# A change to a kernel

A Trainium2 kernel in raw Bass. Each change is traced through the code before it is run; then its result is given, and at the end why.

## The inputs

From the reference program:

~~~python
kernel_name = 'mk_gnn_ffn_d2_gnn_r32_0a91ad'
~~~

The reference program's inputs, by name, type and shape:

~~~text
x: float32 [3125, 256]
src: int32 [50000]
dst: int32 [50000]
edge_type_16: int32 [50000]
L0_gnn_W_self: float32 [3, 256, 256]
L0_gnn_W_neigh: float32 [3, 256, 256]
L0_gnn_bias: float32 [3, 256]
L0_ffn_gamma: float32 [256]
L0_ffn_beta: float32 [256]
L0_ffn_Wr: float32 [256, 8]
L0_ffn_br: float32 [8]
L0_ffn_W1: float32 [8, 256, 512]
L0_ffn_b1: float32 [8, 512]
L0_ffn_W2: float32 [8, 512, 256]
L0_ffn_b2: float32 [8, 256]
L1_gnn_relvectors: float32 [16, 256]
L1_gnn_w_ih: float32 [768, 256]
L1_gnn_w_hh: float32 [768, 256]
L1_gnn_b_ih: float32 [768]
L1_gnn_b_hh: float32 [768]
L1_ffn_gate_w: float32 [256, 16]
L1_ffn_gate_b: float32 [16]
L1_ffn_w1: float32 [16, 256, 512]
L1_ffn_b1: float32 [16, 512]
L1_ffn_w2: float32 [16, 512, 256]
L1_ffn_b2: float32 [16, 256]
L1_ffn_gamma: float32 [256]
L1_ffn_beta: float32 [256]
~~~

## The kernel

This version passes the check below. Parts that the changes do not touch are left out, as marked.

~~~python
from contextlib import ExitStack
import numpy as np
import concourse.bass as bass
from concourse import mybir
F32 = mybir.dt.float32
F16 = mybir.dt.float16
I32 = mybir.dt.int32
ALU = mybir.AluOpType
ACT = mybir.ActivationFunctionType
AX = mybir.AxisListType
P = 128
N_NODES = 3125
# ... lines 13 to 82 left out
def rows(t):
    return bass.ds(t * P, P)
def used_rows(t, whole=False):
    return slice(0, REL_ROW) if isinstance(t, int) and t == NT - 1 and not whole else slice(0, P)
def tile_of(a, t):
    return a[:, bass.ds(t, 1), :].rearrange("p a d -> p (a d)")
# ... lines 89 to 92 left out
def spare_word(a, i):
    return a[:].rearrange("p a n j -> p (a n j)").bitcast(I32)[:, i:i + 1]
def build_counts(nc, ins, cst, dr):
    with ExitStack() as ctx:
        sb = lambda n, s, d=F32: ctx.enter_context(nc.sbuf_tensor(n, s, d))
        sem = cst.semaphores.stage("graph_")
        pb = lambda n: ctx.enter_context(nc.psum_tensor(n, [P, BANK], F32))
        words = cst.counts[:].rearrange("p s n -> p (s n)").bitcast(I32)
# ... lines 101 to 108 left out
        late = cst.counts[:].bitcast(I32)
# ... lines 110 to 112 left out
        limit, limit_key = sb("limit", [P, WG], I32), sb("limit_key", [P, WG], I32)
# ... lines 114 to 116 left out
        block_no, block_i = sb("block_no", [P, WG]), sb("block_i", [P, WG], I32)
        inside, begin, begin_i = sb("inside", [P, WG]), sb("begin", [P, WG]), sb("begin_i", [P, WG], I32)
        key_row, key_place, key_rel, key_node = (sb(f"key_{n}", [P, NWIN], F16) for n in ("row", "place", "rel", "node"))
        missed, trips, trips_i = sb("missed", [P, 2]), sb("trips", [1, 3]), sb("trips_i", [1, 3], I32)
# ... lines 121 to 124 left out
        tail = sb("tail", [1, 2 * P], I32)
# ... lines 126 to 162 left out
        with nc.Block() as block:
# ... lines 164 to 179 left out
            def _(pool):
# ... lines 181 to 195 left out
                for g in range(WG):
                    pool.indirect_dma_start(rows_at[:, g, :], None, blocks, bass.IndirectOffsetOnAxis(
                        ap=block_i[:, g:g + 1], axis=0)).then_inc(rows_loaded[g], 16)
                for g in range(WG):
                    if g < 2:
                        pool.wait_ge(begin_ready, g + 1)
                    pool.indirect_dma_start(edges[:, g, :], None, dr.packed, bass.IndirectOffsetOnAxis(
                        ap=begin_i[:, g:g + 1], axis=0)).then_inc(edges_loaded[g], 16)
# ... lines 204 to 222 left out
            def _(dve):
# ... lines 224 to 259 left out
                def unpack(lo, hi, n):
                    a, s, r, k = (x[:, 0:hi - lo] for x in spare)
                    e = ps_edges[:, 0:hi - lo].bitcast(I32)
# ... lines 263 to 286 left out
                def step(it, b):
                    dve.wait_ge(bank_done, it * BANKS + BANKS)
                    def one_hot(out, numbers, keys, n):
                        mine = keys[:, bass.ds(it * WSTEP, WSTEP)].rearrange("p (a j) -> p a j", a=BANKS)
# ... lines 291 to 325 left out
                edge, node, tile_no, rel, row, u, low_u, key, node_key, tile_off = (x.bitcast(F32) for x in words_of[0:10])
# ... lines 327 to 332 left out
                def slow_step(block, t, c, k):
                    nc.vector.tensor_copy(edge, edge_at[:, bass.ds(block, 1)])
                    dve.drain()
                    e = edge.bitcast(I32)
# ... lines 337 to 341 left out
                    for to, of in ((node, f_node), (tile_no, f_tile), (rel, f_rel), (row, f_row)):
# ... lines 343 to 353 left out
                    nc.vector.tensor_tensor(u, edge_no[:, bass.ds(block, 1)], u, ALU.subtract)
                    nc.vector.tensor_tensor(node_key, node, node_at[here, bass.ds(t, 1)], ALU.subtract)
                    nc.vector.tensor_tensor(key, tile_no, place_at[here, bass.ds(c, 1)], ALU.subtract)
# ... lines 357 to 374 left out
                    nc.vector.tensor_tensor(node_key, node_key, far_at[here, bass.ds(c, 1)], ALU.add)
                    dve.drain()
                    nc.vector.tensor_scalar(is_cell, cell_no[here, :], key, None, ALU.is_equal)
                    nc.vector.tensor_scalar(is_cell_row, cell_no[here, 0:P], row, None, ALU.is_equal)
# ... lines 379 to 381 left out
                    to = cst.counts[:, bass.ds(c * SLOW_S, SLOW_S), bass.ds(t * SLOW_N, SLOW_N)]
                    nc.vector.tensor_tensor(to, ps[0][:, 0:SLOW_S * SLOW_N].rearrange("p (s n) -> p s n", n=SLOW_N), to, ALU.add)
                    dve.drain()
                    to = cst.counts[REST_ROWS, NT - 1, bass.ds(t * SLOW_N, SLOW_N)]
# ... lines 386 to 388 left out
                dve.sem_inc(slow_finished, 1)
# ... lines 390 to 398 left out
            def _(pe):
                pe.sem_inc(bank_done, BANKS * 2)
# ... lines 401 to 468 left out
            def _(act):
                act.dma_start(raw[:, 2], ins["edge_type_16"].rearrange("(p e) -> p e", p=EROWS)).then_inc(edge_loaded, 16)
                nc.scalar.preload_act_table(ACT.Copy)
                act.sem_inc(moved, BANKS * 2)
                def step(it, b):
                    for a in range(BANKS):
                        act.wait_ge(bank_done, (it + 2) * BANKS + a + 1)
                        nc.scalar.copy(cst.counts[:, :, bass.ds((it * BANKS + a) * SUB * WIN, SUB * WIN)].rearrange("p s (j n) -> p s j n", j=SUB),
# ... lines 477 to 500 left out
def project(nc, ins, cst, dr, layer, source, parts):
    norm = layer == 0
    with ExitStack() as ctx:
        tag = f"proj{layer}_"
        sb = lambda n, s, d=F32: ctx.enter_context(nc.sbuf_tensor(tag + n, s, d))
# ... lines 506 to 524 left out
        with nc.Block() as block:
# ... lines 526 to 624 left out
            def _(pool):
                def step(k, b):
# ... lines 627 to 629 left out
                    nc.gpsimd.tensor_tensor(parts[live, bass.ds(t, 1), D:2 * D].rearrange("p a d -> p (a d)"),
                                            rest[b][live, :], cst.lo_scale[live, :], ALU.mult).then_inc(lo_ready, 1)
                tile_loop(pool, step)
def aggregate(nc, ins, cst, dr, tag, parts, target, relu=False, residual=None, relations=False, mixture=None,
              next_layer=None):
    with ExitStack() as ctx:
        sb = lambda n, s, d=F32: ctx.enter_context(nc.sbuf_tensor(tag + n, s, d))
# ... lines 637 to 658 left out
        with nc.Block() as block:
            @block.sync
            def _(sp):
# ... lines 662 to 681 left out
                if mixture is not None:
                    sp.dma_start(weights[:], router.rearrange("(k p) e -> p k e", p=P)).then_inc(w_loaded, 16)
                    for to, row in ((bias, router_bias), (scale, gamma), (shift, beta)):
                        sp.dma_start(to[:], row.partition_broadcast(P)).then_inc(w_loaded, 16)
# ... lines 686 to 693 left out
            def _(pe):
# ... lines 695 to 707 left out
                def step(k, b):
# ... lines 709 to 711 left out
                    for s in range(NT):
                        last = nc.tensor.matmul(ps[b][:], cst.counts[:, s, bass.ds(t * P, P)],
# ... lines 714 to 744 left out
            def _(dve):
                def token(u, b, stores):
# ... lines 747 to 759 left out
                def step(k, b):
# ... lines 761 to 774 left out
                    last = nc.vector.scalar_tensor_tensor(out[b][:], total[b][:], cst.inv_deg[:, bass.ds(t, 1)], own[b][:],
# ... lines 776 to 787 left out
                    if not early(t - 1):
                        token(t - 1, 1 - b, k - 1 + b)
# ... lines 790 to 795 left out
                if mixture is not None:
                    dve.sem_inc(logit_ready, 2)
                loop(dve, step)
                if mixture is not None:
                    token(NT - 1, (NT - 1) % 2, uses((NT - 1) % 2) - 1)
                    for u in (NT - 3, NT - 2, NT - 1):
                        keep_logit(u, u % 2)
def score_rows(nc, cst, dr, tag, x, stats, E, router, router_bias, tokens, logit, beta):
    with ExitStack() as ctx:
        sb = lambda n, s, d=F32: ctx.enter_context(nc.sbuf_tensor(tag + n, s, d))
# ... lines 806 to 818 left out
        with nc.Block() as block:
# ... lines 820 to 861 left out
            def _(dve):
                dve.sem_inc(logit_ready, 2)
# ... lines 864 to 870 left out
                def step(k, b):
# ... lines 872 to 875 left out
                    nc.vector.tensor_scalar(xn[b][:], tile_of(x, t), stats[:, bass.ds(t, 1), 0], inv[:, bass.ds(t, 1)],
# ... lines 877 to 890 left out
def route(nc, cst, dr, tag, E, logit, plan, expert_weights):
    with ExitStack() as ctx:
        sb = lambda n, s, d=F32: ctx.enter_context(nc.sbuf_tensor(tag + n, s, d))
        sem = cst.semaphores.stage(tag)
        pb = lambda n, s: ctx.enter_context(nc.psum_tensor(tag + n, s, F32))
        MT = plan.token.shape[1]
# ... lines 897 to 903 left out
        chosen = [sb(f"chosen{c}", [P, NT, E]) for c in range(2)]
# ... lines 905 to 909 left out
        tiles_i = sb("tiles_i", [P, E], I32)
# ... lines 911 to 915 left out
        slot_part = [[sb(f"slot_part{c}_{i}", [P, NT], I32) for i in range(2)] for c in range(2)]
# ... lines 917 to 928 left out
        with nc.Block() as block:
# ... lines 930 to 954 left out
            def _(dve):
                dve.wait_ge(consts, 1)
                wide = lambda a: a.unsqueeze(2).to_broadcast([P, NT, E])
                for c in range(2):
# ... lines 959 to 966 left out
                    nc.vector.tensor_tensor(chosen[c][:], key[:], wide(least[:]), ALU.is_equal)
                    dve.drain()
                    if c == 0:
                        nc.vector.scalar_tensor_tensor(logit[:], chosen[c][:], -3e38, logit[:], ALU.mult, ALU.add)
                        dve.drain()
                nc.vector.tensor_tensor(either[:], chosen[0][:], chosen[1][:], ALU.add).then_inc(picked, 1)
# ... lines 973 to 988 left out
                nc.vector.tensor_copy(plan.bounds[:, :, 1], ends[0:1, :])
                nc.vector.tensor_tensor(base[:], ends[:], tiles[:], ALU.subtract)
                dve.drain()
                nc.vector.tensor_copy(plan.bounds[:, :, 0], base[0:1, :])
# ... lines 993 to 1002 left out
                for c in range(2):
                    nc.vector.tensor_tensor(key[:], slot[:], chosen[c][:], ALU.mult)
                    dve.drain()
                    nc.vector.tensor_reduce(slot_f[c][:], key[:], AX.X, ALU.add)
                    dve.drain()
                    nc.vector.tensor_copy(plan.slot[c][:], slot_f[c][:])
                    dve.drain()
                    nc.vector.tensor_scalar(slot_part[c][0][:], plan.slot[c][:], P - 1, None, ALU.bitwise_and)
                    nc.vector.tensor_scalar(slot_part[c][1][:], plan.slot[c][:], BITS, None, ALU.logical_shift_right)
                    dve.drain()
                    for i in range(2):
                        nc.vector.tensor_copy(slot_at[c][i][:], slot_part[c][i][:])
                    dve.drain()
                    if c > 0:
                        dve.wait_ge(tokens_known, c)
                    nc.vector.tensor_tensor(token_at[:, 1], number[:, 0:MT, :], to_all(slot_at[c][1][:], MT), ALU.is_equal)
                    nc.vector.tensor_tensor(at_place[:], number[:], to_all(slot_at[c][0][:], P), ALU.is_equal)
                    dve.drain()
                    nc.vector.tensor_tensor(token_at[:, 0], token_at[:, 1], to_all(token_no[:], MT), ALU.mult)
                    dve.drain()
                    dve.sem_inc(placed, 1)
                dve.wait_ge(exp_ready, 1)
                nc.vector.tensor_scalar(least[:], ratio[:], 1.0, None, ALU.add)
                dve.drain()
                nc.vector.reciprocal(plan.weight[0][:], least[:])
                dve.drain()
                nc.vector.tensor_tensor(plan.weight[1][:], plan.weight[0][:], ratio[:], ALU.mult)
                dve.wait_ge(tokens_known, 2)
                nc.vector.tensor_copy(taken[:], ps_token[0][:, 0:MT])
                dve.drain()
                nc.vector.tensor_tensor(taken[:], ps_token[1][:, 0:MT], taken[:], ALU.add)
                dve.drain()
                nc.vector.tensor_scalar(plan.token[:], taken[:], float(HALF), None, ALU.add).then_inc(token_ready, 1)
                nc.vector.tensor_copy(kind[:], ps_token[0][:, MT:2 * MT])
                dve.drain()
                nc.vector.scalar_tensor_tensor(kind[:], ps_token[1][:, MT:2 * MT], 2.0, kind[:], ALU.mult, ALU.add)
                dve.drain()
                nc.vector.scalar_tensor_tensor(taken[:], kind[:], float(NP), taken[:], ALU.mult, ALU.add)
                nc.vector.tensor_scalar(kind[:], kind[:], 0.0, spare_row[:, 0:1], ALU.is_equal, ALU.mult)
                dve.drain()
                nc.vector.scalar_tensor_tensor(plan.row[:], taken[:], float(HALF - NP), kind[:], ALU.add, ALU.add)
            @block.gpsimd
            def _(pool):
                iota = lambda out, pattern, step, base=0: nc.gpsimd.iota(out, pattern, base=base, channel_multiplier=step,
                                                                         allow_small_or_imprecise_dtypes=True)
                iota(expert_no[:], [[0, NT], [1, E]], 0)
                nc.gpsimd.memset(ones[:], 1.0)
                nc.gpsimd.memset(first_of[:], 1.0)
                pool.drain()
                nc.gpsimd.memset(first_of[:, :, 0:1], 0.0).then_inc(consts, 1)
                iota(token_no[:], [[P, NT]], 1, -HALF)
                iota(spare_row[:], [[0, 1]], 1, 3 * NP - HALF)
                iota(number[:], [[1, P], [0, NT]], 0).then_inc(numbered, 1)
                pool.wait_ge(token_ready, 1)
                for b in range(2):
                    pool.indirect_dma_start(expert_weights.fetched[:, b, :], None, dr.tokens, bass.IndirectOffsetOnAxis(
                        ap=plan.token[:, b:b + 1], axis=0)).then_inc(expert_weights.fetch_done[b], 16)
def open_experts(ctx, nc, cst, tag, experts, w1, w2, b1, buffers):
    weights = Weights()
    sb = lambda n, s: ctx.enter_context(nc.sbuf_tensor(tag + n, s, F32))
    sem = cst.semaphores.stage(tag)
    weights.up = [sb(f"up{b}", [P, KD, HID]) for b in range(buffers)]
    weights.down = [sb(f"down{b}", [P, KH, D]) for b in range(buffers)]
    weights.b1, weights.b1_rows, weights.b1_loaded = b1, sb("b1_rows", [experts * KH, P]), sem("b1_loaded")
    weights.fetched, weights.fetch_done = sb("fetched", [P, 2, D]), [sem(f"fetch_done{b}") for b in range(2)]
    weights.loaded = [sem(f"w_loaded{b}") for b in range(buffers)]
    weights.w1, weights.w2, weights.buffers, weights.experts = w1, w2, buffers, experts
    return weights
def load_expert(sp, weights, e, b):
    sp.dma_start(weights.up[b][:], weights.w1[bass.ds(e, 1)].rearrange("a (k p) h -> p (a k) h", p=P)).then_inc(
        weights.loaded[b], 16)
    sp.dma_start(weights.down[b][:], weights.w2[bass.ds(e, 1)].rearrange("a (k p) d -> p (a k) d", p=P)).then_inc(
        weights.loaded[b], 16)
def run_experts(nc, cst, dr, tag, weights, b2, function, plan):
    with ExitStack() as ctx:
        sb = lambda n, s, d=F32: ctx.enter_context(nc.sbuf_tensor(tag + n, s, d))
        sem = cst.semaphores.stage(tag)
        pb = lambda n, s: ctx.enter_context(nc.psum_tensor(tag + n, s, F32))
        E, B = weights.experts, weights.buffers
        up, down, w_loaded = weights.up, weights.down, weights.loaded
        b1_rows, b1_loaded = weights.b1_rows, weights.b1_loaded
        b1_col = sb("b1_col", [P, E * KH])
        b2_all = sb("b2_all", [P, E, D])
# ... lines 1086 to 1092 stand in the diff
        ps_x, ps_y, ps_b = pb("ps_x", [P, KD, P]), pb("ps_y", [P, BANK]), pb("ps_b", [P, BANK])
        ps_h = [pb(f"ps_h{c}", [P, BANK]) for c in range(KH)]
        b1_turned, b2_loaded = sem("b1_turned"), sem("b2_loaded")
        x_turned, xT_ready = sem("x_turned"), sem("xT_ready")
        h_ready, hT_ready, y_product, y_ready = sem("h_ready"), sem("hT_ready"), sem("y_product"), sem("y_ready")
        y_stored, y_free = sem("y_stored"), sem("y_free")
        row_ready, store_begun = sem("row_ready"), sem("store_begun")
        most = max_tiles(E)
        def bounds(engine, e):
            _, (start, end) = nc.values_load_multi_w_load_instructions(
                plan.bounds[0:1, bass.ds(e, 1), :].rearrange("p e c -> p (e c)"), engines=[engine.engine],
                min_val=0, max_val=most)
            return start, nc.s_assert_within(end, 1, most, skip_runtime_bounds_check_because="an expert has a tile")
        def expert_loop(engine, step):
            with engine.Fori(0, E // B) as k:
                for b in range(B):
                    step(k * B + b, k, b, *bounds(engine, k * B + b))
        with nc.Block() as block:
            @block.sync
            def _(sp):
                def pass_tiles(e):
                    _, end = bounds(sp, e)
                    sp.wait_ge(y_ready, end + 1)
                sp.dma_start(b2_all[:], b2.partition_broadcast(P)).then_inc(b2_loaded, 16)
                with sp.Fori(0, E // B - 1) as k:
                    for b in range(B):
                        pass_tiles(k * B + b)
                        load_expert(sp, weights, k * B + (b + B), b)
            @block.gpsimd
            def _(pool):
                total = pool.value_load(plan.bounds[0:1, E - 1, 1:2], min_val=1, max_val=most)
                pool.sem_inc(y_free, 2)
# ... lines 1125 to 1146 stand in the diff
                for b in range(2):
                    fetch(1, b)
                    store(0, b)
                pairs = nc.s_assert_within((total + 1) // 2 + 1, 3, most // 2 + 2,
                                           skip_runtime_bounds_check_because="an expert has a tile")
                with pool.Fori(2, pairs) as k:
                    for b in range(2):
                        fetch(k, b)
                        store(k - 1, b)
                pool.wait_ge(y_stored, pairs * 32 - 32)
                for b in range(2):
                    pool.wait_ge(fetch_done[b], pairs * 16 + 16)
            @block.tensor
            def _(pe):
                pe.wait_ge(b1_loaded, 16)
                nc.tensor.transpose(ps_b[:, 0:E * KH], b1_rows[:], cst.ident[0:E * KH, 0:E * KH]).then_inc(b1_turned, 1)
                def turn(q):
                    pe.wait_ge(x_ready, q + 1)
                    for c in range(KD):
                        last = nc.tensor.transpose(ps_x[:, c, :], x[:, c * P:(c + 1) * P], cst.ident[:])
                    last.then_inc(x_turned, 1)
                turn(0)
                def step(e, k, b, start, end):
                    with pe.Fori(start, end) as q:
                        pe.wait_ge(w_loaded[b], k * 32 + 32)
                        pe.wait_ge(xT_ready, q + 1)
                        for c in range(KH):
                            for i in range(KD):
                                last = nc.tensor.matmul(ps_h[c][:, 0:P], up[b][:, i, c * P:(c + 1) * P], xT[:, i, :],
                                                        start=i == 0, stop=i == KD - 1)
                            last.then_inc(h_ready, 1)
                        turn(q + 1)
                        pe.wait_ge(y_ready, q + 1)
                        for c in range(KH):
                            if c % 2 == 0:
                                pe.wait_ge(hT_ready, q * KH + (c + 2))
                            last = nc.tensor.matmul(ps_y[:, 0:D], hT[:, c, :], down[b][:, c, :],
                                                    start=c == 0, stop=c == KH - 1)
                        last.then_inc(y_product, 1)
                expert_loop(pe, step)
            @block.scalar
            def _(act):
                nc.scalar.preload_act_table(function)
                act.wait_ge(b1_turned, 1)
                nc.scalar.copy(b1_col[:], ps_b[:, 0:E * KH])
                act.drain()
                def step(e, k, b, start, end):
                    with act.Fori(start, end) as q:
                        for c in range(KH):
                            act.wait_ge(h_ready, q * KH + (c + 1))
                            nc.scalar.activation(hT[:, c, :], ps_h[c][:, 0:P], function,
                                                 bias=b1_col[:, bass.ds(e * KH + c, 1)]).then_inc(hT_ready, 1)
                expert_loop(act, step)
            @block.vector
            def _(dve):
                dve.sem_inc(y_ready, 1)
                dve.wait_ge(fetch_ready, 1)
                nc.vector.tensor_copy(x[:], fetched[:, 0, :]).then_inc(x_ready, 1)
                dve.wait_ge(x_turned, 1)
# ... lines 1206 to 1229 stand in the diff
    final = output is not None
    with ExitStack() as ctx:
        sb = lambda n, s, d=F32: ctx.enter_context(nc.sbuf_tensor(tag + n, s, d))
        pair = lambda n, s, d=F32: [sb(f"{n}{b}", s, d) for b in range(2)]
        sem = cst.semaphores.stage(tag)
        B = 4
        y = [[sb(f"y{b}_{c}", [P, D]) for c in range(2)] for b in range(B)]
        mixed, out, small = pair("mixed", [P, D]), pair("out", [P, D]), pair("small", [P, 10])
        got = [sem(f"got{b}") for b in range(B)]
        stored = [sem(f"stored{b}") for b in range(2)]
        var_ready, std_ready, taken = sem("var_ready"), sem("std_ready"), sem("taken")
        begun, inverted = sem("begun"), sem("inverted")
        if final:
            normal, scale, w_loaded = pair("normal", [P, D]), sb("gamma", [P, D]), sem("w_loaded")
            centred, ready = sem("centred"), sem("ready")
        else:
            x = [sb(f"x{b}", [P, D]) for b in range(B)]
            hn, rest = pair("hn", [P, D]), pair("rest", [P, D])
            hn_stored = [sem(f"hn_stored{b}") for b in range(2)]
            normed, hi_ready, rest_ready, lo_ready = sem("normed"), sem("hi_ready"), sem("rest_ready"), sem("lo_ready")
            rels = slice(REL_ROW, REL_ROW + N_REL)
            vectors = sb("vectors", [P, D])
            v_loaded, cleared = sem("v_loaded"), sem("cleared")
            v_hi_ready, v_rest_ready = sem("v_hi_ready"), sem("v_rest_ready")
        loop = lambda engine, step: tile_loop(engine, step, n=B, ahead=2, behind=2)
        buffer = lambda k, b: (k * 2 + b // 2, b % 2)
        with nc.Block() as block:
            @block.sync
            def _(sp):
                if final:
                    sp.dma_start(scale[:], gamma.partition_broadcast(P)).then_inc(w_loaded, 16)
                def load(t, b):
                    if not final:
                        sp.dma_start(x[b][:], source[rows(t), :]).then_inc(got[b], 16)
                    for c in range(2):
                        sp.dma_start(y[b][c][:], dr.chosen[bass.ds(c * NP + t * P, P), :]).then_inc(got[b], 16)
                def store_normed(u, b):
                    sp.wait_ge(normed, u + 1)
                    sp.dma_start(normed_out[rows(u), :], hn[b % 2][:]).then_inc(hn_stored[b % 2], 16)
                def step(k, b):
                    t = k * B + b
                    sp.wait_ge(taken, t + 1)
                    if not past(t + B):
                        load(t + B, b)
                    if final:
                        sp.wait_ge(ready, t + 1)
                    if not final:
                        sp.dma_start(target[rows(t), :], out[b % 2][:]).then_inc(stored[b % 2], 16)
                        if not early(t - 1):
                            store_normed(t - 1, b + 1)
                    elif past(t + 1):
                        sp.dma_start(output[t * P:N_NODES, :], out[b % 2][0:LAST, :]).then_inc(stored[b % 2], 16)
                    else:
                        sp.dma_start(output[rows(t), :], out[b % 2][:]).then_inc(stored[b % 2], 16)
                for b in range(B):
                    load(b, b)
                if not final:
                    sp.dma_start(vectors[rels, :], relvectors).then_inc(v_loaded, 16)
                tile_loop(sp, step, n=B, ahead=B, behind=2)
                if not final:
                    store_normed(NT - 1, NT - 1)
                for b in range(2):
                    sp.wait_ge(stored[b], 16 * uses(b))
                    if not final:
                        sp.wait_ge(hn_stored[b], 16 * uses(b))
            @block.gpsimd
            def _(pool):
                if not final:
                    nc.gpsimd.memset(parts[REL_ROW:P, NT - 1, :], 0.0).then_inc(cleared, 1)
            @block.scalar
            def _(act):
                nc.scalar.preload_act_table(ACT.Sqrt)
                def split(u, b):
                    act.wait_ge(normed, u + 1)
                    live = used_rows(u)
                    nc.scalar.copy(tile_of(parts, u)[live, 0:D], hn[b % 2][live, :]).then_inc(hi_ready, 1)
                def low(u, b):
                    act.wait_ge(rest_ready, u + 1)
                    live = used_rows(u)
                    nc.scalar.activation(tile_of(parts, u)[live, D:2 * D], rest[b % 2][live, :], ACT.Copy,
# ... lines 1310 to 1331 left out
            def _(dve):
# ... lines 1333 to 1356 left out
                def step(k, b):
# ... lines 1358 to 1364 left out
                    nc.vector.scalar_tensor_tensor(mixed[d][:], y[b][0][:], plan.weight[0][:, bass.ds(t, 1)], start,
# ... lines 1366 to 1374 left out
                    nc.vector.scalar_tensor_tensor(whole[d][:], y[b][1][:], plan.weight[1][:, bass.ds(t, 1)], mixed[d][:],
# ... lines 1376 to 1406 left out
def gru(nc, ins, cst, dr, sums, states, source, result, stats):
    G = 3 * D
    GC = G // P
    with ExitStack() as ctx:
        sb = lambda n, s, d=F32: ctx.enter_context(nc.sbuf_tensor("gru_" + n, s, d))
# ... lines 1412 to 1419 left out
        before = [sb(f"before{b}", [P, D]) for b in range(B)]
# ... lines 1421 to 1444 left out
        with nc.Block() as block:
# ... lines 1446 to 1518 left out
            def _(dve):
# ... lines 1520 to 1525 left out
                def finish(t, d):
# ... lines 1527 to 1529 left out
                    out = result[:, bass.ds(t, 1), :].rearrange("p a d -> p (a d)")
# ... lines 1531 to 1537 left out
                def step(k, b):
# ... lines 1539 to 1544 left out
                    dve.sem_inc(pre_ready, 1)
# ... lines 1546 to 1558 left out
def four_blocks(nc, ins, out):
    scratch = lambda n, r, c=D: nc.dram_tensor(n, [r, c], F32, kind="Internal").ap()
    dr = Scratch()
    dr.x0, dr.x1, dr.x2 = (scratch(f"x{i}", NP) for i in range(3))
    dr.h1, dr.h2 = scratch("h1", NP), scratch("h2", NP)
    dr.own, dr.hn, dr.red = scratch("own", NP), scratch("hn", NP), scratch("red", NP)
    dr.packed = nc.dram_tensor("packed", [N_EDGES + 2 * P, 1], I32, kind="Internal").ap()
    dr.tokens, dr.chosen = scratch("tokens", NP), scratch("chosen", 2 * NP + P)
    with ExitStack() as ctx:
        sb = lambda n, s, d=F32: ctx.enter_context(nc.sbuf_tensor(n, s, d))
        cst = Resident()
        cst.semaphores = Semaphores(nc)
        cst.ident, cst.ones, cst.before = sb("ident", [P, P]), sb("ones", [P, P]), sb("before", [P, P])
        cst.lo_scale, cst.eps = sb("lo_scale", [P, D]), sb("eps", [P, 1])
        with ExitStack() as graph:
# ... lines 1574 to 1592 left out
            def plan_for(stack, tag, experts):
                pb = lambda n, s, d=F32: stack.enter_context(nc.sbuf_tensor(tag + n, s, d))
                plan = Plan()
                plan.weight = [pb(f"weight{c}", [P, NT]) for c in range(2)]
                plan.slot = [pb(f"slot{c}", [P, NT], I32) for c in range(2)]
                plan.bounds = pb("bounds", [1, experts, 2], I32)
                plan.token, plan.row = (pb(n, [P, max_tiles(experts) + 6], I32) for n in ("token", "row"))
                return plan
            with ExitStack() as mix:
                plan = plan_for(mix, "mix0_", E0)
                cst.semaphores.clear()
                with ExitStack() as matrices:
                    weights = open_experts(matrices, nc, cst, "experts0_", E0, ins["L0_ffn_W1"], ins["L0_ffn_W2"],
                                           ins["L0_ffn_b1"], 2)
                    route(nc, cst, dr, "route0_", E0, logit0, plan, weights)
                    run_experts(nc, cst, dr, "experts0_", weights, ins["L0_ffn_b2"], ACT.Gelu, plan)
                with nc.sbuf_tensor("parts_rel", [P, NT, 2 * D], F16) as parts:
                    combine(nc, cst, dr, "combine0_", plan, source=dr.x1, target=dr.x2, parts=parts, normed_out=dr.hn,
# ... lines 1611 to 1615 left out
        with ExitStack() as mix:
            plan = plan_for(mix, "mix1_", E1)
# ... lines 1618 to 1623 left out
            route(nc, cst, dr, "route1_", E1, logit1, plan, weights)
            run_experts(nc, cst, dr, "experts1_", weights, ins["L1_ffn_b2"], ACT.Relu, plan)
            combine(nc, cst, dr, "combine1_", plan, tokens=tokens, base=x3, gamma=ins["L1_ffn_gamma"], output=out)
# ... lines 1627 to 1641 left out
~~~

## The check

Each version is built for the chip and then run in the instruction-level simulator with its race detector on. The run must end, and the outputs must be finite and agree with the reference within bounds. A version can fail by a data race, a semaphore race, a deadlock, NaN or inf, wrong values, a read of memory that it has not written, or a refusal by the build. The simulator fills memory that was never written with NaN and refuses most reads of bytes that still belong to an earlier tile.

## Change 1, to the kernel above

~~~diff
--- before.py
+++ after.py
@@ -1086,7 +1086,7 @@
         fetched, fetch_done = weights.fetched, weights.fetch_done
         x, x_ready = sb("x", [P, D]), sem("x_ready")
         index_ready, fetch_begun, fetch_ready = sem("index_ready"), sem("fetch_begun"), sem("fetch_ready")
-        index, row = ([sb(f"{n}{b}", [P, 1], I32) for b in range(2)] for n in ("index", "row"))
+        index, row = (sb(n, [P, 2], I32) for n in ("index", "row"))
         xT = sb("xT", [P, KD, P])
         hT = sb("hT", [P, KH, P])
         y = sb("y", [P, 2, D])
@@ -1125,22 +1125,20 @@
                 def fetch(k, b):
                     pool.wait_ge(fetch_done[b], k * 16 + 16)
                     pool.sem_inc(fetch_ready, 1)
-                    nc.gpsimd.tensor_copy(index[b][:], plan.token[:, bass.ds(k * 2 + (b + 2), 1)]).then_inc(index_ready, 1)
                     pool.wait_ge(index_ready, k * 2 + (b + 1))
                     pool.wait_ge(x_ready, k * 2 + (b + 1))
                     pool.sem_inc(fetch_begun, 1)
                     pool.indirect_dma_start(fetched[:, b, :], None, dr.tokens, bass.IndirectOffsetOnAxis(
-                        ap=index[b][:], axis=0)).then_inc(fetch_done[b], 16)
+                        ap=index[:, b:b + 1], axis=0)).then_inc(fetch_done[b], 16)
                 def store(k, b):
                     first = isinstance(k, int) and k == 0 and b == 0
                     if not first:
                         pool.wait_ge(y_stored, k * 32 + b * 16)
                         pool.sem_inc(y_free, 1)
-                    nc.gpsimd.tensor_copy(row[b][:], plan.row[:, bass.ds(k * 2 + b, 1)]).then_inc(row_ready, 1)
                     pool.wait_ge(row_ready, k * 2 + (b + 1))
                     pool.wait_ge(y_ready, k * 2 + (b + 2))
                     pool.sem_inc(store_begun, 1)
-                    pool.indirect_dma_start(dr.chosen, bass.IndirectOffsetOnAxis(ap=row[b][:], axis=0), y[:, b, :],
+                    pool.indirect_dma_start(dr.chosen, bass.IndirectOffsetOnAxis(ap=row[:, b:b + 1], axis=0), y[:, b, :],
                                             None).then_inc(y_stored, 16)
                 for b in range(2):
                     fetch(0, b)
@@ -1206,24 +1204,29 @@
                 nc.vector.tensor_copy(xT[:], ps_x[:]).then_inc(xT_ready, 1)
                 dve.wait_ge(fetch_ready, 2)
                 nc.vector.tensor_copy(x[:], fetched[:, 1, :]).then_inc(x_ready, 1)
+                nc.vector.tensor_copy(index[:], plan.token[:, 2:4]).then_inc(index_ready, 2)
                 dve.wait_ge(b2_loaded, 16)
                 def step(e, k, b, start, end):
                     with dve.Fori(start, end) as q:
                         dve.wait_ge(x_turned, q + 2)
                         nc.vector.tensor_copy(xT[:], ps_x[:]).then_inc(xT_ready, 1)
                         dve.wait_ge(fetch_ready, q + 3)
+                        nc.vector.tensor_copy(index[:, bass.ds(q % 2, 1)], plan.token[:, bass.ds(q + 4, 1)]).then_inc(index_ready, 1)
                         nc.vector.tensor_copy(x[:], fetched[:, bass.ds(q % 2, 1), :].rearrange("p a d -> p (a d)")).then_inc(
                             x_ready, 1)
                         dve.wait_ge(y_product, q + 1)
                         dve.wait_ge(y_free, q + 1)
+                        nc.vector.tensor_copy(row[:, bass.ds(q % 2, 1)], plan.row[:, bass.ds(q, 1)]).then_inc(row_ready, 1)
                         nc.vector.tensor_tensor(y[:, bass.ds(q % 2, 1), :].rearrange("p a d -> p (a d)"), ps_y[:, 0:D],
                                                 b2_all[:, bass.ds(e, 1), :].rearrange("p a d -> p (a d)"),
                                                 ALU.add).then_inc(y_ready, 1)
                 expert_loop(dve, step)
                 total = dve.value_load(plan.bounds[0:1, E - 1, 1:2], min_val=1, max_val=most)
                 dve.wait_ge(store_begun, total + 0)
+                dve.sem_inc(row_ready, 1)
                 dve.sem_inc(y_ready, 1)
                 dve.wait_ge(fetch_begun, total + 2)
+                dve.sem_inc(index_ready, 1)
                 dve.sem_inc(x_ready, 1)
 def combine(nc, cst, dr, tag, plan, source=None, target=None, parts=None, normed_out=None, relvectors=None, tokens=None,
             base=None, gamma=None, output=None):
~~~

### Trace

1. The diff, hunk by hunk.
 - Hunk 1: `index` and `row` become single tiles `[P, 2]` I32, replacing two pairs of `[P, 1]` tiles.
 - Hunk 2, Pool `fetch`: the copy into `index[b]` with its `index_ready` increment goes. The wait on `index_ready` stays, and the gather reads `index[:, b:b + 1]`.
 - Hunk 2, Pool `store`: the copy into `row[b]` with its `row_ready` increment goes. The wait on `row_ready` stays, and the scatter reads `row[:, b:b + 1]`.
 - Hunk 3, Vector: a prologue copy of `plan.token[:, 2:4]` into `index[:]` with `index_ready` +2; per trip q, one copy into `index` and one into `row`, +1 each; after the loops, one extra +1 on each of the two semaphores.

2. Space and offsets. Two tiles of 8 bytes per partition stand where four of 4 bytes stood, so growth is negligible. Column 1 starts 4 bytes in, a multiple of the I32 size. Vector may write and read SBUF, and both sources are I32 like the destinations.

3. Loop writes of `index`: may a Vector copy overwrite a column that a gather still reads? Trip q waits `dve.wait_ge(fetch_ready, q + 3)`. Number the fetches n = 2k + b; `fetch(k, b)` raises `fetch_ready` to n + 1, so trip q follows the opening of fetch n = q + 2. That increment comes after `pool.wait_ge(fetch_done[b], k * 16 + 16)`, which covers the earlier gather using column b. For q = 0, n = 2, column 0: fetch_done[0] ≥ 32 means fetch 0 has landed. For q = 5, n = 7, column 1: fetch 5 has landed. The overwrite is ordered. The column loaded is `q + 4`, and the removed line used k * 2 + b + 2 = n + 2 = q + 4, so the number is unchanged.

4. Loop writes of `row`: trip q waits `dve.wait_ge(y_free, q + 1)`. `y_free` starts at 2, and store n ≥ 1 raises it to n + 2 after `y_stored` ≥ 16n. Trip q = 2 needs 3, which store 1 gives after store 0 has landed; trip q = 7 needs 8, given by store 6 after stores 0 to 5 have landed. Column q % 2 was last read by store q - 2, so it is free. The reader waits `row_ready` ≥ n + 1, which trip n's copy supplies.

5. The tail, with T = `total`. For T odd, pairs = (T + 1) / 2 + 1, the last fetch is T + 2 and the last store is T. `index_ready` reaches 2 + T + 1 = T + 3, exactly what fetch T + 2 asks; `row_ready` reaches T + 1, exactly what store T asks. Store T then reuses `row[:, 1]` from tile T - 2, while `y[:, 1, :]` also still holds tile T - 2, so it repeats that store with the same bytes, after `y_stored` ≥ 16T. For T even, the last fetch is T + 1 and the last store T - 1, and the extra increments are spare. The added `row_ready` increment follows `store_begun` ≥ T and the added `index_ready` increment follows `fetch_begun` ≥ T + 2, neither of which can be met before the ordinary increments of that semaphore have arrived. The counts at the end therefore agree, provided the run gets there.

6. The start on Pool. In `for b in range(2): fetch(0, b)`, the first call is fetch(0, 0):
 - `pool.wait_ge(fetch_done[b], k * 16 + 16)`: fetch_done[0] ≥ 16, supplied by the gather that `route` issued with `expert_weights.fetch_done[b]`.
 - `pool.sem_inc(fetch_ready, 1)`: fetch_ready = 1.
 - `pool.wait_ge(index_ready, k * 2 + (b + 1))`: index_ready ≥ 1.
 In the removed form Pool supplied that value itself, one line earlier. Now it has to come from Vector.

7. The start on Vector, in program order:
 - `dve.sem_inc(y_ready, 1)`.
 - `dve.wait_ge(fetch_ready, 1)`: passes with the value from step 6; x is copied and x_ready = 1.
 - `dve.wait_ge(x_turned, 1)`: TensorE's `turn(0)` waits only for x_ready ≥ 1 after the b1 transpose, so it arrives; xT is copied.
 - `dve.wait_ge(fetch_ready, 2)`.
 - then the copy of `fetched[:, 1, :]`, and only after it `nc.vector.tensor_copy(index[:], plan.token[:, 2:4]).then_inc(index_ready, 2)`.
 Does fetch_ready become 2 without index_ready? Its second increment is in fetch(0, 1), the next call on Pool, which comes after the whole of fetch(0, 0). Pool stands inside fetch(0, 0) with index_ready = 0. Vector stands at fetch_ready ≥ 2 with the value 1.

8. Can anything else break the circle? The printed body shows `fetch_ready` raised only in `fetch`, and `index_ready` raised only by the prologue copy, the loop copy and the tail `sem_inc`, all later on Vector than the blocked wait. Both semaphores are made in `run_experts`, so no other stage has them. Each of the two waits sits in its own engine's program and holds back what follows there. The circle is: Pool needs index_ready 1, which needs Vector past fetch_ready 2, which needs Pool past index_ready 1.

9. Does it depend on timing or data? Neither wait lies in a conditional, and `fetch(0, 0)` runs for every T. In the first call of `run_experts`, `experts0_`, the values freeze at fetch_ready = 1, index_ready = 0, x_ready = 1. TensorE comes to stand in its loop: its h products may finish, then `turn(1)` waits for x_ready ≥ 2, which never comes.

10. Remaining place: the +2 on the prologue copy. The Trainium skill's overview says compute semaphores go up by 1, yet it does not say that a larger step on an engine instruction is refused. That is a small doubt about the build, and the copy is never reached at run time in any case.

11. Weighing. Column reuse, source columns and tail counts hold in steps 3 to 5. The circle in steps 6 to 8 is certain on every schedule and comes in the opening of the first expert stage, before any gather by the changed index is issued. A refusal of the +2 is only possible. The forecast is that the run stops with Pool and Vector waiting on each other.

Verdict before the run: it deadlocks (chance of passing: 3 in 100).

### Result

The version deadlocked.

~~~text
DeadlockException: Deadlock detected!
simulate(): machine quiescent with 11 timeline(s) still parked — deadlock:
  Core 0: DVE waits for PL, PL waits for DVE.
  The program has branches, so an instruction said to be still to come may never run.
  Core 0: DVE is stuck at I-6291 (TensorCopy, kernel.py:1206): experts0_fetch_ready (Sem117) is 1 and must be >= 2. PL I-5845 (EventSemaphore, just before kernel.py:1131) would add 1, but comes 3 instructions after I-5840, where PL is stuck; 4 more instructions would add to it.
  Core 0: PL is stuck at I-5840 (EventSemaphore, just before kernel.py:1131): experts0_index_ready (Sem115) is 0 and must be >= 1. DVE I-6292 (TensorCopy, kernel.py:1207) would add 2, but comes 1 instruction after I-6291, where DVE is stuck; 3 more instructions would add to it.
  Core 0: PE is stuck at I-6031 (Matmult, kernel.py:1164): experts0_x_ready (Sem114) is 1 and must be >= 2. DVE I-6291 (TensorCopy, kernel.py:1206) would add 1, but DVE is stuck at it; 3 more instructions would add to it.
  Core 0: ACT is stuck at I-11353 (FusedRegOps, just before kernel.py:1195): experts0_h_ready (Se
~~~

## Trying a fix

Steps 6 to 8 found it: DVE I-6291 holds `experts0_fetch_ready` at 1 of 2, PL I-5840 `experts0_index_ready` at 0 of 1, and I-6292 follows the blocked copy. The prologue copy must come before either `fetch_ready` wait; Pool's opening needs it without Pool's help.

~~~diff
--- before.py
+++ after.py
@@ -1199,4 +1199,5 @@
             def _(dve):
                 dve.sem_inc(y_ready, 1)
+                nc.vector.tensor_copy(index[:], plan.token[:, 2:4]).then_inc(index_ready, 2)
                 dve.wait_ge(fetch_ready, 1)
                 nc.vector.tensor_copy(x[:], fetched[:, 0, :]).then_inc(x_ready, 1)
@@ -1205,5 +1206,4 @@
                 dve.wait_ge(fetch_ready, 2)
                 nc.vector.tensor_copy(x[:], fetched[:, 1, :]).then_inc(x_ready, 1)
-                nc.vector.tensor_copy(index[:], plan.token[:, 2:4]).then_inc(index_ready, 2)
                 dve.wait_ge(b2_loaded, 16)
                 def step(e, k, b, start, end):
~~~

The copy needs only `plan.token` from the earlier stage, so `index_ready` reaches 2 before Vector waits on Pool. Later, fetch n raises `fetch_ready` to n + 1 before it asks for trip n - 2's index, so no second circle forms. Counts and space are unchanged. The remaining risk is a fault hidden by the early stop, above all in the odd tail, where store T repeats tile T - 2; the counts there come out exact, so passing is likely. Chance of passing: 88 in 100.

The patched version passed the check.

The run confirms that both expert stages now end and that outputs and races pass; the patched version was not run on a chip. The patch cures the fault and gives up no part of the change. The cause says the copy "must come before either `fetch_ready` wait", which is too strong: `dve.wait_ge(fetch_ready, 1)` is met before Pool blocks, so any place ahead of `dve.wait_ge(fetch_ready, 2)` breaks the circle.

## Why change 1 failed

Each engine runs its own stream in order and stops at an unmet wait; that rule comes from the code and the message. Before the change Pool's own `tensor_copy(index[b][:], ...)` raised `index_ready` one line above its wait, so no circle existed. A chip would hang too: the Trainium skill's page on debugging hangs lists an unsatisfiable set of semaphore waits as a cause of a hang.

The trace in hindsight. Steps 6 to 8 decided it, and they hold. Step 5 says of the last store for odd T that "`row[:, 1]` from tile T - 2" is reused. T + 1 row increments come from T trips plus the tail, and for T odd store T uses column 1, last written by trip T - 2, so this recounts correctly.

The first run already settles step 10's doubt about the build: the version was built and simulated, and the message says that I-6292 "would add 2". Steps 3 to 5, on column reuse and tail counts, agree with the pass of the patched version in the simulator, which runs only the T of the check's inputs; that pass settles nothing about a chip.

To carry over. When a producer that signals a semaphore moves from the waiting engine to another, list the waits ahead of it in its new stream, and check that none needs, directly or through other engines, an increment that stands behind the consumer's wait.
